# A change to a kernel

A Trainium2 kernel in Tile for eight cores. Each change is traced through the code before it is run; then its result is given, and at the end why.

## The reference

~~~python
import numpy as np
import jax
import jax.numpy as jnp
def _softmax(x, axis=-1):
    return jax.nn.softmax(x, axis=axis)
def _gelu(x):
    return jax.nn.gelu(x, approximate=True)
def _silu(x):
    return jax.nn.silu(x)
def _sigmoid(x):
    return jax.nn.sigmoid(x)
def _layernorm(x, axis=-1, eps=1e-05):
    m = jnp.mean(x, axis=axis, keepdims=True)
    v = jnp.var(x, axis=axis, keepdims=True)
    return (x - m) / jnp.sqrt(v + eps)
def _scatter_add(tgt, idx, src, axis=0):
    return tgt.at[idx].add(src)
def _segment_sum(src, seg, n):
    return jax.ops.segment_sum(src, seg, n)
kernel_name = 'mk_rec_standalone_d1_rec_r8_078547'
def setup_float32(seed: int=0):
    np.random.seed(seed)
    _w = jnp.asarray
    def _rec_inputs():
        import jax
        import jax.numpy as jnp
        _rk = jax.random.key(0)
        r_inputs = -4.11716e-05 + 1 * jax.random.normal(jax.random.fold_in(_rk, 1), (2048, 64, 256), jnp.float32)
        return r_inputs
    r_inputs = _rec_inputs()
    def _L0_rec_setup():
        import jax, jax.numpy as jnp
        import numpy as np
        B, N, D = (1024, 64, 256)
        key = jax.random.key(0)
        inputs = jax.random.normal(key, (B, N, D), dtype=jnp.float32)
        return {'inputs': inputs}
    _L0_rec_all = _L0_rec_setup()
    _L0_rec_in = {k: v for k, v in _L0_rec_all.items() if k in ()}
    del _L0_rec_all
    return {'r_inputs': r_inputs}
def reference_float32(r_inputs):
    import jax
    import jax.numpy as jnp
    def _L0_rec_ref(inputs):
        import jax, jax.numpy as jnp
        import numpy as np
        B, N, D = (1024, 64, 256)
        Z = jnp.einsum('bnd,bmd->bnm', inputs, inputs)
        n = inputs.shape[1]
        li, lj = jnp.tril_indices(n, k=-1)
        return Z[:, li, lj]
    y = _L0_rec_ref(r_inputs)
    return y
_drawn_inputs = setup_float32
def setup_float32(seed=0):
    import zlib
    import numpy as np
    out = dict(_drawn_inputs(seed))
    spreads = {}
    factors = {}
    for name, (base, spread) in spreads.items():
        noise = np.random.default_rng([zlib.crc32(name.encode()), seed]).standard_normal(out[name].shape)
        drawn = base * np.exp(spread * noise) if base else spread * noise
        out[name] = jnp.asarray(drawn.astype(out[name].dtype))
    for name, factor in factors.items():
        out[name] = (out[name] * factor).astype(out[name].dtype)
    return out
def setup_inputs():
    return {k: jnp.asarray(v).astype(jnp.bfloat16) for k, v in setup_float32(0).items()}
def reference(**inputs):
    out = reference_float32(**{k: v.astype(jnp.float32) for k, v in inputs.items()})
    return jax.tree.map(lambda v: v.astype(jnp.bfloat16), out)
~~~

## The kernel

This version passes the check below.

~~~python
import numpy as np
from concourse import mybir
import concourse.bass as bass
from concourse.ordered_engine_set import OrderedEngineSet
from concourse.libnrt import PhysicalAddress, get_dma_mask_from_physical, logical_to_physical_core_id
BF = mybir.dt.bfloat16
F32 = mybir.dt.float32
SP = mybir.EngineType.SP
PE = mybir.EngineType.PE
POOL = mybir.EngineType.Pool
NB = 9
NU = 2 * NB - 1
OWN0 = 112 * NU
OWN_U = 9
OWN_B = (OWN_U + 1) // 2
PARTS = [(2 * k, 2 * k + 2, 0, 112) for k in range(5)] + [(10, 11, 0, 112), (11, 12, 0, 112)]
PARTS += [(12, 14, 64, 112), (12, 14, 0, 64), (14, 16, 64, 112), (14, 15, 0, 64), (15, 16, 0, 64)]
PARTS += [(16, 17, 64, 112), (16, 17, 0, 64)]
RING = 6
FILL = 12
AHEAD = 4
EDGES = [0, 276, 861, 1431, 2016]
HSEG = 195
HORD = [2, 0, 1]
CW = 3 * HSEG
def input_shard_spec():
    return {}
def _segments():
    segs = [[] for _ in range(4)]
    for i in range(1, 64):
        o = i * (i - 1) // 2
        j = 0
        while j < i:
            cg = max(c for c in range(4) if EDGES[c] <= o + j)
            h, e0 = divmod(o + j - EDGES[cg], HSEG)
            e = min(i, EDGES[cg] + (h + 1) * HSEG - o, EDGES[cg + 1] - o)
            segs[cg].append((cg, h, e0, i, j, e))
            j = e
    for t in segs:
        t.sort(key=lambda v: HORD.index(v[1]))
    order, busy = [], [0.0] * 4
    while any(segs):
        cg = min((c for c in range(4) if segs[c]), key=lambda c: busy[c])
        v = segs[cg].pop(0)
        busy[cg] += max(25.0, 2 * (v[5] - v[4]) * 0.52)
        order.append(v)
    last = [max(n for n, v in enumerate(order) if v[1] == h) for h in range(3)]
    return order, last
def _part(u, rank):
    slot = 16 * (7 - rank)
    return next(i for i, (u0, u1, p0, p1) in enumerate(PARTS) if u0 <= u < u1 and p0 <= slot < p1)
def _phys(arm, rank):
    return logical_to_physical_core_id(arm.logical - arm.logical % 8 + rank, arm.node_id_4, trn_type="TRN2")
def _split(mask, n):
    bits = [b for b in range(16) if mask >> b & 1]
    per = len(bits) // n
    return [sum(1 << b for b in bits[i * per : (i + 1) * per]) for i in range(n)]
def kernel(tc, ins, outs):
    nc = tc.nc
    x, out = ins["r_inputs"], outs[0]
    order, last_of = _segments()
    perm = [(n % 2) * 32 + n // 2 for n in range(64)]
    sel_np = np.zeros((128, 2, 64), np.float32)
    for c in range(2):
        for j in range(64):
            sel_np[c * 64 + perm[j], c, j] = 1.0
    sel_dram = nc.inline_tensor(sel_np.reshape(128, 128).astype(mybir.dt.np(BF)))
    pid = nc.sync.partition_id()
    others = pid != 0
    is0 = pid == 0
    with (
        tc.sbuf_pool(name="sb", bufs=1) as sb,
        tc.psum_pool(name="ps", bufs=1) as ps,
    ):
        sel = sb.tile([128, 2, 64], BF, name="sel")
        X = [sb.tile([128, 4, 512], BF, name=f"X{k}") for k in range(RING)]
        XT = [sb.tile([128, 4, 4, 2, 32, 2], BF, name=f"XT{k}") for k in range(2)]
        zs = sb.tile([128, 64, 2, 2, 4], BF, name="zs")
        ot = [sb.tile([128, 2, CW], BF, name=f"ot{k}") for k in range(NB)]
        land = [sb.tile([112, 2, 2016], BF, name=f"land{k}") for k in range(NB)]
        junk = sb.tile([128, 4], BF, name="junk")
        warm = sb.tile([128, 512], BF, name="warm")
        pg = [ps.tile([128, 4, 8, 64], F32, name=f"pg{k}") for k in range(2)]
        po = pg[1][:, 0:3].rearrange("p h (c e) m -> p h c (e m)", c=2)
        xl = [tc.alloc_semaphore(f"xl{j}") for j in range(2 * NU)]
        gsem, psem, osem = (tc.alloc_semaphore(n) for n in ("gsem", "psem", "osem"))
        tready = [[tc.alloc_semaphore(f"tready{h}{s}") for s in range(2)] for h in range(2)]
        zready = [tc.alloc_semaphore(f"zready{h}") for h in range(2)]
        vsem = tc.alloc_semaphore("vsem")
        wsem = tc.alloc_semaphore("wsem")
        ssem = tc.alloc_semaphore("ssem")
        done = {(osem, k + 2): [ot[k]] for k in range(NB - 2)}
        done[(osem, NB + 1)] = [ot[NB - 2]]
        done[(osem, NB + 3)] = [ot[NB - 1], sel, zs, warm, junk] + pg + X + XT
        with tc.tile_critical(done=done):
            nc.scalar.dma_start(out=sel[:].rearrange("p c j -> p (c j)"), in_=sel_dram[:]).then_inc(ssem, 16)
            nc.vector.memset(warm[:], 1.0).then_inc(wsem, 1)
            nc.vector.memset(pg[1][:, 0:3], 0.0).then_inc(vsem, NB)
            nc.vector.memset(junk[:, 0:1], 0.0).then_inc(zready[1], 1)
            nc.vector.memset(junk[:, 1:2], 0.0).then_inc(osem, 1)
            full = (nc.vector.partition_id() != 0) * 16
            for u in range(NU):
                for s2 in range(2):
                    nc.vector.wait_ge(xl[2 * u + s2], 16 if u < OWN_U else full)
                    if u >= 2:
                        nc.vector.wait_ge(gsem, 2 * (u - 2) + s2 + 1)
                    tin = X[u % RING][:].rearrange("p (c s) (h b e) -> p s c h b e", s=2, h=2, b=4)
                    tout = XT[u % 2][:].rearrange("p b (c s) h r e -> p s c h b (r e)", s=2)
                    nc.vector.transpose(tout[:, s2].bitcast(F32), tin[:, s2].bitcast(F32)).then_inc(tready[u % 2][s2], 1)
            for k in (NB - 2, NB - 1):
                if k == NB - 1:
                    nc.vector.wait_ge(gsem, 4 * NB - 2)
                    nc.vector.tensor_copy(
                        zs[:, :, 0, :, 2:4].rearrange("p m s g -> p g s m"), pg[0][:, 2:4, 0:2, :]
                    ).then_inc(vsem, 1)
                nc.vector.wait_ge(psem, 3 * k + 2)
                nc.vector.tensor_copy(
                    ot[k][:, :, HSEG * HORD[1] : HSEG * HORD[1] + HSEG], po[:, HORD[1], :, 0:HSEG]
                ).then_inc(osem, 1)
            def gram(half, s2):
                t = XT[half]
                for st in range(8):
                    cb, par = divmod(st, 2)
                    for c in range(2):
                        for g in range(4):
                            a = t[32 * g : 32 * g + 32, cb, 2 * c + s2, :, :, par].rearrange("p h r -> p (h r)")
                            mm = nc.tensor.matmul(
                                pg[half][64 * c : 64 * c + 64, g, s2, :], a, a,
                                start=(st == 0), stop=(st == 7),
                            )
                mm.then_inc(gsem, 1)
            def rows():
                for n, (cg, h, o, a, j0, j1) in enumerate(order):
                    mm = nc.tensor.matmul(
                        po[32 * cg : 32 * cg + 16, h, :, o : o + j1 - j0],
                        zs[:, perm[a]].rearrange("p a b c -> p (a b c)"),
                        sel[:, :, j0:j1],
                        start=True, stop=True,
                    )
                    if n in last_of:
                        mm.then_inc(psem, 1)
            nc.tensor.wait_ge(wsem, 1)
            for _ in range(FILL):
                nc.tensor.matmul(pg[0][:, 0], warm[:, 0:128], warm[:], start=True, stop=True)
            with nc.Fori(0, 2, engines=OrderedEngineSet([PE]), head_slot={PE: 0}) as turn, nc.tensor.If(turn > 0):
                nc.tensor.wait_ge(ssem, 16)
                with nc.tensor.Fori(1, NB + 1) as j:
                    nc.tensor.wait_ge(zready[0], j)
                    nc.tensor.matmul(pg[0][:, 0], warm[:, 0:128], warm[:], start=True, stop=True)
                    nc.tensor.wait_ge(tready[0][0], j)
                    gram(0, 0)
                    with nc.tensor.If(j > 1):
                        nc.tensor.wait_ge(zready[1], j)
                        nc.tensor.wait_ge(vsem, j)
                        rows()
                    nc.tensor.wait_ge(tready[0][1], j)
                    gram(0, 1)
                    with nc.tensor.If(j < NB):
                        nc.tensor.wait_ge(osem, j)
                        for s2 in range(2):
                            nc.tensor.wait_ge(tready[1][s2], j)
                            gram(1, s2)
            nc.tensor.wait_ge(zready[1], NB + 1)
            nc.tensor.wait_ge(vsem, NB + 1)
            rows()
            nc.scalar.wait_ge(wsem, 1)
            nc.scalar.copy(junk[:, 2:3], warm[:, 0:1]).then_inc(zready[0], 1)
            for k in range(NB):
                for h in range(2 if k < NB - 1 else 1):
                    g1 = 4 if k < NB - 1 else 2
                    nc.scalar.wait_ge(gsem, 4 * k + 2 * h + 2)
                    nc.scalar.copy(
                        zs[:, :, h, :, 0:g1].rearrange("p m s g -> p g s m"), pg[h][:, 0:g1, 0:2, :]
                    ).then_inc(zready[h if k < NB - 1 else 1], 1)
                for n, h in enumerate(HORD):
                    if k >= NB - 2 and n == 1:
                        continue
                    nc.scalar.wait_ge(psem, 3 * k + n + 1)
                    cp = nc.scalar.copy(ot[k][:, :, HSEG * h : HSEG * h + HSEG], po[:, h, :, 0:HSEG])
                cp.then_inc(osem, 1)
            def load(u, src, stride, flag):
                rows = src.rearrange("(c b) a d -> c b a d", b=stride)
                for s2 in range(2):
                    n = 2 * u + s2
                    if u >= RING:
                        nc.sync.wait_ge(tready[u % 2][s2], ((u - RING) // 2 + 1) * flag)
                    if n >= AHEAD:
                        nc.sync.wait_ge(xl[n - AHEAD], 16 * flag)
                    half = rows[:, 4 * s2 : 4 * s2 + 4].rearrange("c g (r h) d -> (g r) c (h d)", h=2)
                    dst = X[u % RING][:].rearrange("p (c s) f -> s p c f", s=2)
                    nc.sync.dma_start(out=dst[s2], in_=half).then_inc(xl[n], 16)
            with nc.sync.If(others):
                for u in range(NU):
                    load(u, x[bass.ds((7 - pid) * 16 + 112 * u, 16)], 8, others)
            with nc.sync.If(is0):
                for u in range(OWN_U):
                    k, h = divmod(u, 2)
                    w = 16 if u < OWN_U - 1 else 8
                    r = OWN0 + 32 * k + 8 * h
                    load(u, x[r : r + 2 * w], w, is0)
        with tc.collective(
            replica_groups=[list(range(8))], sems=len(PARTS), shared_outs=[l[:] for l in land]
        ) as cc:
            for arm in tc.SwitchCoreId([POOL]):
                rank = arm.logical % 8
                to = _phys(arm, 0)
                pa = PhysicalAddress.from_phys(to)
                if rank == 0:
                    cc.wait_entry_barrier(synchronizes=[])
                    bits = [get_dma_mask_from_physical(_phys(arm, r), to).bit_count() for r in range(8)]
                    for sem, (u0, u1, p0, p1) in zip(cc.sems, PARTS):
                        n = (u1 - u0) * sum(bits[r] for r in range(1, 8) if p0 <= 16 * (7 - r) < p1)
                        cc.wait_inc(sem, n, acquire=[land[u0 // 2][p0:p1, u0 % 2 : u0 % 2 + u1 - u0]])
                    continue
                masks = _split(get_dma_mask_from_physical(_phys(arm, rank), to), 8)
                for u in range(NU):
                    k, h = divmod(u, 2)
                    tr = []
                    for t, m in enumerate(masks):
                        c, p = divmod(2 * t, 8)
                        d = 16 * (7 - rank) + 8 * c + p
                        dst = land[k][d : d + 2, h]
                        sem = cc.sems[_part(u, rank)].sem
                        pieces = []
                        for cg in range(4):
                            e0, e1 = EDGES[cg : cg + 2]
                            q = 32 * cg + 8 * h + p
                            to_row = bass.Dst(dst[:, e0:e1], rid=pa.rid, pnc=pa.pnc, write_sem=sem)
                            pieces.append(([ot[k][q : q + 2, c, 0 : e1 - e0]], [to_row]))
                        tr.append(bass.RemoteDMATransfer(dma_engine_mask=m, pieces=pieces))
                    cc.remote_dma_fused(tr)
        with tc.manual_schedule(engines={SP}), tc.If(is0):
            for k, (u0, u1, p0, p1) in enumerate(PARTS):
                cuts = [(u0, u1, p0, p1)]
                if k == len(PARTS) - 1:
                    cuts = [(u0, u1, p0, 48), (u0, u1, 48, p1)]
                elif u1 - u0 == 2 and p0 == 0:
                    cuts = [(u0, u0 + 1, p0, p1), (u0 + 1, u1, p0, p1)]
                for a, b, p0, p1 in cuts:
                    rows = out[112 * a : 112 * b, :].rearrange("(h p) e -> p h e", p=112)
                    nc.sync.dma_start(out=rows[p0:p1], in_=land[a // 2][p0:p1, a % 2 : a % 2 + b - a])
                if k < OWN_B:
                    c, q = (2, 16) if 2 * k + 1 < OWN_U else (2, 8)
                    r = OWN0 + 32 * k
                    for cg in range(4):
                        e0, e1 = EDGES[cg : cg + 2]
                        nc.sync.dma_start(
                            out=out[r : r + c * q, e0:e1].rearrange("(c q) e -> q c e", c=c),
                            in_=ot[k][32 * cg : 32 * cg + q, :, 0 : e1 - e0],
                        )
~~~

## The check

Each version is built for the chip and then run in the instruction-level simulator with its race detector on. The run must end, and the outputs must be finite and agree with the reference within bounds. A version can fail by a data race, a semaphore race, a deadlock, NaN or inf, wrong values, a read of memory that it has not written, or a refusal by the build. The simulator fills memory that was never written with NaN and refuses most reads of bytes that still belong to an earlier tile. Tile gives a tile its slot at its first write; tiles of one tag take their slots in the order in which the code first writes them, while other ready work may be reordered; a deadlock over slots is found when the kernel is built.

## Change 1, to the kernel above

~~~diff
--- before.py
+++ after.py
@@ -9,13 +9,15 @@
 PE = mybir.EngineType.PE
 POOL = mybir.EngineType.Pool
 NB = 9
-NU = 2 * NB - 1
-OWN0 = 112 * NU
-OWN_U = 9
-OWN_B = (OWN_U + 1) // 2
-PARTS = [(2 * k, 2 * k + 2, 0, 112) for k in range(5)] + [(10, 11, 0, 112), (11, 12, 0, 112)]
+NU = 2 * NB
+LONE = 6
+OWN_U = 8
+OWN_B = OWN_U // 2
+OWN0 = 112 * (NU - 1) + 16
+PARTS = [(0, 2, 0, 112), (2, 4, 0, 112), (4, 6, 0, 112), (6, 7, 96, 112), (7, 8, 0, 112)]
+PARTS += [(8, 10, 0, 112), (10, 11, 0, 112), (11, 12, 0, 112)]
 PARTS += [(12, 14, 64, 112), (12, 14, 0, 64), (14, 16, 64, 112), (14, 15, 0, 64), (15, 16, 0, 64)]
-PARTS += [(16, 17, 64, 112), (16, 17, 0, 64)]
+PARTS += [(16, 18, 64, 112), (16, 17, 0, 64), (17, 18, 0, 64)]
 RING = 6
 FILL = 12
 AHEAD = 4
@@ -49,6 +51,8 @@
 def _part(u, rank):
     slot = 16 * (7 - rank)
     return next(i for i, (u0, u1, p0, p1) in enumerate(PARTS) if u0 <= u < u1 and p0 <= slot < p1)
+def _row(u):
+    return 112 * u if u < LONE else 112 * u - 96
 def _phys(arm, rank):
     return logical_to_physical_core_id(arm.logical - arm.logical % 8 + rank, arm.node_id_4, trn_type="TRN2")
 def _split(mask, n):
@@ -68,6 +72,7 @@
     pid = nc.sync.partition_id()
     others = pid != 0
     is0 = pid == 0
+    is1 = pid == 1
     with (
         tc.sbuf_pool(name="sb", bufs=1) as sb,
         tc.psum_pool(name="ps", bufs=1) as ps,
@@ -89,34 +94,32 @@
         vsem = tc.alloc_semaphore("vsem")
         wsem = tc.alloc_semaphore("wsem")
         ssem = tc.alloc_semaphore("ssem")
-        done = {(osem, k + 2): [ot[k]] for k in range(NB - 2)}
-        done[(osem, NB + 1)] = [ot[NB - 2]]
-        done[(osem, NB + 3)] = [ot[NB - 1], sel, zs, warm, junk] + pg + X + XT
+        done = {(osem, k + 2): [ot[k]] for k in range(NB - 1)}
+        done[(osem, NB + 2)] = [ot[NB - 1], sel, zs, warm, junk] + pg + X + XT
         with tc.tile_critical(done=done):
             nc.scalar.dma_start(out=sel[:].rearrange("p c j -> p (c j)"), in_=sel_dram[:]).then_inc(ssem, 16)
             nc.vector.memset(warm[:], 1.0).then_inc(wsem, 1)
             nc.vector.memset(pg[1][:, 0:3], 0.0).then_inc(vsem, NB)
             nc.vector.memset(junk[:, 0:1], 0.0).then_inc(zready[1], 1)
             nc.vector.memset(junk[:, 1:2], 0.0).then_inc(osem, 1)
-            full = (nc.vector.partition_id() != 0) * 16
+            vpid = nc.vector.partition_id()
+            full, lone = (vpid != 0) * 16, (vpid < 2) * 16
             for u in range(NU):
                 for s2 in range(2):
-                    nc.vector.wait_ge(xl[2 * u + s2], 16 if u < OWN_U else full)
+                    nc.vector.wait_ge(xl[2 * u + s2], lone if u == LONE else 16 if u < OWN_U else full)
                     if u >= 2:
                         nc.vector.wait_ge(gsem, 2 * (u - 2) + s2 + 1)
                     tin = X[u % RING][:].rearrange("p (c s) (h b e) -> p s c h b e", s=2, h=2, b=4)
                     tout = XT[u % 2][:].rearrange("p b (c s) h r e -> p s c h b (r e)", s=2)
                     nc.vector.transpose(tout[:, s2].bitcast(F32), tin[:, s2].bitcast(F32)).then_inc(tready[u % 2][s2], 1)
-            for k in (NB - 2, NB - 1):
-                if k == NB - 1:
-                    nc.vector.wait_ge(gsem, 4 * NB - 2)
-                    nc.vector.tensor_copy(
-                        zs[:, :, 0, :, 2:4].rearrange("p m s g -> p g s m"), pg[0][:, 2:4, 0:2, :]
-                    ).then_inc(vsem, 1)
-                nc.vector.wait_ge(psem, 3 * k + 2)
-                nc.vector.tensor_copy(
-                    ot[k][:, :, HSEG * HORD[1] : HSEG * HORD[1] + HSEG], po[:, HORD[1], :, 0:HSEG]
-                ).then_inc(osem, 1)
+            def evacuate(copy, g0, g1, s2):
+                return copy(zs[:, :, 1, s2, g0:g1].rearrange("p m g -> p g m"), pg[1][:, g0:g1, s2, :])
+            nc.vector.wait_ge(gsem, 4 * NB)
+            evacuate(nc.vector.tensor_copy, 2, 4, 1).then_inc(vsem, 1)
+            nc.vector.wait_ge(psem, 3 * NB - 1)
+            nc.vector.tensor_copy(
+                ot[NB - 1][:, :, HSEG * HORD[1] : HSEG * HORD[1] + HSEG], po[:, HORD[1], :, 0:HSEG]
+            ).then_inc(osem, 1)
             def gram(half, s2):
                 t = XT[half]
                 for st in range(8):
@@ -146,7 +149,6 @@
                 nc.tensor.wait_ge(ssem, 16)
                 with nc.tensor.Fori(1, NB + 1) as j:
                     nc.tensor.wait_ge(zready[0], j)
-                    nc.tensor.matmul(pg[0][:, 0], warm[:, 0:128], warm[:], start=True, stop=True)
                     nc.tensor.wait_ge(tready[0][0], j)
                     gram(0, 0)
                     with nc.tensor.If(j > 1):
@@ -155,11 +157,11 @@
                         rows()
                     nc.tensor.wait_ge(tready[0][1], j)
                     gram(0, 1)
-                    with nc.tensor.If(j < NB):
-                        nc.tensor.wait_ge(osem, j)
-                        for s2 in range(2):
-                            nc.tensor.wait_ge(tready[1][s2], j)
-                            gram(1, s2)
+                    nc.tensor.matmul(pg[1][:, 3], warm[:, 0:128], warm[:], start=True, stop=True)
+                    nc.tensor.wait_ge(osem, j)
+                    for s2 in range(2):
+                        nc.tensor.wait_ge(tready[1][s2], j)
+                        gram(1, s2)
             nc.tensor.wait_ge(zready[1], NB + 1)
             nc.tensor.wait_ge(vsem, NB + 1)
             rows()
@@ -167,37 +169,46 @@
             nc.scalar.copy(junk[:, 2:3], warm[:, 0:1]).then_inc(zready[0], 1)
             for k in range(NB):
                 for h in range(2 if k < NB - 1 else 1):
-                    g1 = 4 if k < NB - 1 else 2
                     nc.scalar.wait_ge(gsem, 4 * k + 2 * h + 2)
                     nc.scalar.copy(
-                        zs[:, :, h, :, 0:g1].rearrange("p m s g -> p g s m"), pg[h][:, 0:g1, 0:2, :]
-                    ).then_inc(zready[h if k < NB - 1 else 1], 1)
+                        zs[:, :, h].rearrange("p m s g -> p g s m"), pg[h][:, :, 0:2, :]
+                    ).then_inc(zready[h], 1)
+                if k == NB - 1:
+                    nc.scalar.wait_ge(gsem, 4 * NB - 1)
+                    evacuate(nc.scalar.copy, 0, 4, 0)
+                    nc.scalar.wait_ge(gsem, 4 * NB)
+                    evacuate(nc.scalar.copy, 0, 2, 1).then_inc(zready[1], 1)
                 for n, h in enumerate(HORD):
-                    if k >= NB - 2 and n == 1:
+                    if k == NB - 1 and n == 1:
                         continue
                     nc.scalar.wait_ge(psem, 3 * k + n + 1)
                     cp = nc.scalar.copy(ot[k][:, :, HSEG * h : HSEG * h + HSEG], po[:, h, :, 0:HSEG])
                 cp.then_inc(osem, 1)
-            def load(u, src, stride, flag):
-                rows = src.rearrange("(c b) a d -> c b a d", b=stride)
+            def load(u, rows, flag):
                 for s2 in range(2):
                     n = 2 * u + s2
                     if u >= RING:
                         nc.sync.wait_ge(tready[u % 2][s2], ((u - RING) // 2 + 1) * flag)
                     if n >= AHEAD:
-                        nc.sync.wait_ge(xl[n - AHEAD], 16 * flag)
+                        lone = flag is others and (n - AHEAD) // 2 == LONE
+                        nc.sync.wait_ge(xl[n - AHEAD], 16 * (is1 if lone else flag))
                     half = rows[:, 4 * s2 : 4 * s2 + 4].rearrange("c g (r h) d -> (g r) c (h d)", h=2)
                     dst = X[u % RING][:].rearrange("p (c s) f -> s p c f", s=2)
                     nc.sync.dma_start(out=dst[s2], in_=half).then_inc(xl[n], 16)
             with nc.sync.If(others):
                 for u in range(NU):
-                    load(u, x[bass.ds((7 - pid) * 16 + 112 * u, 16)], 8, others)
+                    r = bass.ds((7 - pid) * 16 + _row(u), 16) if u != LONE else slice(_row(u) + 96, _row(u) + 112)
+                    rows = x[r].rearrange("(c b) a d -> c b a d", b=8)
+                    if u != LONE:
+                        load(u, rows, others)
+                        continue
+                    with nc.sync.If(is1):
+                        load(u, rows, is1)
             with nc.sync.If(is0):
                 for u in range(OWN_U):
                     k, h = divmod(u, 2)
-                    w = 16 if u < OWN_U - 1 else 8
-                    r = OWN0 + 32 * k + 8 * h
-                    load(u, x[r : r + 2 * w], w, is0)
+                    rows = x[OWN0 + 32 * k : OWN0 + 32 * k + 32].rearrange("(c b) a d -> c b a d", b=16)
+                    load(u, rows[:, 8 * h : 8 * h + 8], is0)
         with tc.collective(
             replica_groups=[list(range(8))], sems=len(PARTS), shared_outs=[l[:] for l in land]
         ) as cc:
@@ -214,6 +225,8 @@
                     continue
                 masks = _split(get_dma_mask_from_physical(_phys(arm, rank), to), 8)
                 for u in range(NU):
+                    if u == LONE and rank != 1:
+                        continue
                     k, h = divmod(u, 2)
                     tr = []
                     for t, m in enumerate(masks):
@@ -237,14 +250,13 @@
                 elif u1 - u0 == 2 and p0 == 0:
                     cuts = [(u0, u0 + 1, p0, p1), (u0 + 1, u1, p0, p1)]
                 for a, b, p0, p1 in cuts:
-                    rows = out[112 * a : 112 * b, :].rearrange("(h p) e -> p h e", p=112)
+                    rows = out[_row(a) : _row(a) + 112 * (b - a), :].rearrange("(h p) e -> p h e", p=112)
                     nc.sync.dma_start(out=rows[p0:p1], in_=land[a // 2][p0:p1, a % 2 : a % 2 + b - a])
                 if k < OWN_B:
-                    c, q = (2, 16) if 2 * k + 1 < OWN_U else (2, 8)
                     r = OWN0 + 32 * k
                     for cg in range(4):
                         e0, e1 = EDGES[cg : cg + 2]
                         nc.sync.dma_start(
-                            out=out[r : r + c * q, e0:e1].rearrange("(c q) e -> q c e", c=c),
-                            in_=ot[k][32 * cg : 32 * cg + q, :, 0 : e1 - e0],
+                            out=out[r : r + 32, e0:e1].rearrange("(c q) e -> q c e", c=2),
+                            in_=ot[k][32 * cg : 32 * cg + 16, :, 0 : e1 - e0],
                         )
~~~

### Trace

1. The hunks in order.
   - Constants: `NU = 18`, `LONE = 6`, `OWN_U = 8`, `OWN_B = 4`, `OWN0 = 112*17+16 = 1920`; `PARTS` goes from 14 to 16 entries.
   - New `_row(u)`, `is1`, `vpid`, `lone`; `xl` grows from 34 to 36 semaphores.
   - `done`: `ot[k]` at `osem` k+2 for k=0..7, the rest at 11.
   - Vector tail: one PSUM read of `pg[1]`, one `ot[8]` copy.
   - PE: the warm matmul moves to `pg[1][:, 3]`; `gram(1, s2)` runs on all nine trips.
   - Scalar tail: `pg[1]` is evacuated in pieces on k=8.
   - Loads, sends and stores follow the lone unit.

2. Do the rows still tile 0..2047? `_row(5)=560` covers 560..671. The lone unit loads `_row(6)+96 = 672` to 687. `_row(7)=688`, and `_row(17)=1808` ends at 1919. `OWN0=1920` plus 4*32 gives 2048. Every row is covered once.

3. Parts. Rank 1 has slot 96, and `(6, 7, 96, 112)` counts rank 1 only; the other ranks `continue` at `u == LONE`. Its store takes `out[576:688]` rows 96..111, which is 672..687. Two-unit parts (0,2), (2,4), (4,6), (8,10), (12,14), (14,16) and (16,18) never contain unit 6, so `_row(a)` plus 112 per unit is right. `land[3][0:96, 0]` is never written, and no part reads it.

4. Core 0 loads. The slice `rows[:, 8*h : 8*h+8]` with `b=16` names rows 16c+8h+b, the rows the former offset view named. The store sends `ot[k][32cg+q, c]` to row 16c+q, and partition q is 8h+4s+g from the `zs` column order. These agree.

5. Can ranks 2..7 hang or read unwritten bytes on the unloaded unit 6? `lone` is 0 there, so the vector wait passes and the transpose reads `X[0]`, which holds unit 0. For n=16,17 the load waits on `xl[12]`, `xl[13]` for `16 * is1`, which is 0 there and 16 on rank 1. Unit 12 reuses `X[0]` after `tready[0] >= 4`, meaning units 0, 2, 4 and 6 have been transposed. Unit 17 needs `tready[1] >= 6`, through unit 11 in slot 5. On core 0, units 8..17 reread slots filled by units 2..7. No hang, no unwritten read.

6. Counts. `osem`: the memset gives 1 and k=0..7 bring it to 9; PE at j=9 waits for 9, so batch 7 is out of `po`. Then scalar and vector each add one on k=8, making 11 as `done` expects. `zready[1]`: 1, plus eight h=1 copies, plus the last evacuate, is 10. `vsem`: 9+1 is 10. The last `rows()` waits for 10 and 10. The unsignalled scalar copies of `zs[:, :, 0]` and of half 0 sit ahead of the signalled one on ScalarE, whose queue the Trainium skill's PSUM page calls strict FIFO. That page also says engine-attached increments fire on instruction completion.

7. Moved warm matmul. `pg[1][:, 3]` is a whole 2 KiB bank, outside `po` (banks 0..2 of `pg[1]`). Its last reader is the scalar h=1 copy of batch j-2. For j=2 and later `zready[1] >= j` is awaited before `rows()`, ahead of this matmul; at j=1 there is no reader. The operands `warm` and F32 PSUM are legal. At j=9 it precedes gram(1,0), hence also `gsem` 35. Closed by `nc.tensor.wait_ge(zready[1], j)`.

8. Could the new vector and scalar reads of `zs` targets disturb earlier `rows()`? Batch 7's `rows()` runs at j=9 before `gram(0, 1)`, and scalar's k=8 writes wait for `gsem >= 34`. PE finishes matmuls in program order, so `zs` is free.

9. Now the split evacuation of `pg[1]`. The tile is `[128, 4, 8, 64]` F32, so index g is one bank (8*64*4 = 2048 bytes) and s2 picks columns inside that bank: s2=0 is bytes 0..255, s2=1 is bytes 256..511. `gram(1, s2)` writes `pg[half][64*c : 64*c+64, g, s2, :]` for c in 0..1 and g in 0..3, so each half touches all four banks in all four quadrants.

10. At j=9 `gsem` stands at 34 after `gram(0, 1)`, 35 after `gram(1, 0)`, 36 after `gram(1, 1)`. Scalar runs `nc.scalar.wait_ge(gsem, 4 * NB - 1)`, that is 35, then `evacuate(nc.scalar.copy, 0, 4, 0)`, which reads `pg[1][:, 0:4, 0, :]`: banks 0..3, all partitions. What holds PE off? After incrementing to 35, PE waits only for `tready[1][1] >= 9` and then issues the 64 matmuls of `gram(1, 1)` into those same banks. No wait on PE refers to the scalar copy.

11. Do they overlap in time? Unit 17's second transpose waits for `gsem >= 2*15+2 = 32` and its load. On core 0 `full` is 0, so that transpose depends on `gsem` 32, reached at j=8, well ahead of `gsem` 35. PE then runs straight into `gram(1, 1)`. With 64 matmuls at no less than about 25 ns, that is over 1.5 µs, while the scalar copy of 256 elements starts on 35. They overlap on core 0; elsewhere a late load could separate them, but nothing orders them.

12. Different columns do not excuse it. The Trainium skill's PSUM page says a TensorE write and a ScalarE read in one bank and quadrant at once collide even at disjoint columns, raising `PSUM_COLLISION`. The previous version waited for both halves of a Gram before reading and split engines by g, so by bank.

13. A second place: vector, on `gsem >= 36`, reads banks 2..3 at s2=1, with no wait on the scalar copy of half 0 over banks 0..3. If scalar starts late, two readers share a bank. That is possible rather than certain, since scalar usually finishes during `gram(1, 1)`. The signalled scalar piece (banks 0..1) against vector (banks 2..3) is disjoint.

14. The last `rows()` overwrites `po` only after both evacuations signal. Whether 16 collective semaphores fit is not decided by the printed lines.

15. Weighing: the row map, parts, semaphore counts and lone unit close. The scalar read of `pg[1]` half 0 against PE's `gram(1, 1)` in the same banks is unordered and, on core 0, concurrent; it ranks above the vector/scalar pair. The forecast is a PSUM bank conflict flagged as a data race. The remaining doubt is whether the detector compares banks rather than bytes.

Verdict before the run: it fails with a data race (chance of passing: 23 in 100).

### Result

The version failed with a data race.

~~~text
concourse.bass_interp.WorkerRaceCondition: Worker process crashed during simulation: 1 (exit code 1), 2 (exit code 1), 3 (exit code 1), 4 (exit code 1), 5 (exit code 1), 6 (exit code 1), 7 (exit code 1), 8 (exit code 1)
Worker 1 raised bass_rust.PsumBankConflict: PSUM bank conflict (core 0): Activation READ(pg1_134) and the earlier PE WRITE(pg1_134) both use PSUM bank 4, partitions 0-31, and nothing orders them: the earlier instruction is PE instruction #2822 and engine Activation is only synchronized with PE instructions through #2813. Two engines may not access one 2048-byte PSUM bank within the same 32-partition quadrant at the same time, reads included and whether or not their bytes overlap (here partitions 0-63 on PE and 0-127 on Activation): the bank is one single-ported RAM per partition and the hardwa [cut]
Prior Instruction I-569 :  PE Matmult out=[dt.float32@pg1_134_set+64:[[2048, 64], [1, 64]]] in=[dt.bfloat16@XT1_111_set+129:[[2048, 32], [2, 64]], dt.bfloat16@XT1_111_set+129:[[2048, 32], [2, 64]]] start_tensor_calc=False stop_tensor_calc=False tile_size=(32, 64) tile_position=(0, 0)  layer=timed_kernel
Current Instruction I-787 : ACT TensorCopy wait:S[gsem]>=35 out=[dt.bfloat16@zs_112_set+8:[[1024, 128], [1, 4], [16, 64]]] in=[dt.float32@pg1_134_set:[[2048, 128], [512, 4], [1, 64]]]  layer=timed_kernel
Prior Instruction Traceback:
File "kernel.py", line 164, in kernel
gram(1, s2)
File "kernel.py", line 130, in gram
mm = nc.tensor.matmul(
~~~

## Trying a fix

Step 10 found it. The message's Activation READ waiting `S[gsem]>=35` is `evacuate(nc.scalar.copy, 0, 4, 0)`; PE #2822 is a `gram(1, s2)` matmul, beyond synchronized #2813, in bank 4. Waiting for 36 and splitting by g also cures step 13's reader pair. The message is cut.

~~~diff
--- before.py
+++ after.py
@@ -113,8 +113,8 @@
                     tout = XT[u % 2][:].rearrange("p b (c s) h r e -> p s c h b (r e)", s=2)
                     nc.vector.transpose(tout[:, s2].bitcast(F32), tin[:, s2].bitcast(F32)).then_inc(tready[u % 2][s2], 1)
-            def evacuate(copy, g0, g1, s2):
-                return copy(zs[:, :, 1, s2, g0:g1].rearrange("p m g -> p g m"), pg[1][:, g0:g1, s2, :])
+            def evacuate(copy, g0, g1):
+                return copy(zs[:, :, 1, :, g0:g1].rearrange("p m s g -> p g s m"), pg[1][:, g0:g1, 0:2, :])
             nc.vector.wait_ge(gsem, 4 * NB)
-            evacuate(nc.vector.tensor_copy, 2, 4, 1).then_inc(vsem, 1)
+            evacuate(nc.vector.tensor_copy, 2, 4).then_inc(vsem, 1)
             nc.vector.wait_ge(psem, 3 * NB - 1)
             nc.vector.tensor_copy(
@@ -175,8 +175,6 @@
                     ).then_inc(zready[h], 1)
                 if k == NB - 1:
-                    nc.scalar.wait_ge(gsem, 4 * NB - 1)
-                    evacuate(nc.scalar.copy, 0, 4, 0)
                     nc.scalar.wait_ge(gsem, 4 * NB)
-                    evacuate(nc.scalar.copy, 0, 2, 1).then_inc(zready[1], 1)
+                    evacuate(nc.scalar.copy, 0, 2).then_inc(zready[1], 1)
                 for n, h in enumerate(HORD):
                     if k == NB - 1 and n == 1:
~~~

At `gsem` 36 both last Grams are complete; ScalarE reads banks 0 and 1 of `pg[1]`, VectorE banks 2 and 3, and the last `rows()` waits for both. Each engine still signals once, so `zready[1]` and `vsem` reach 10, and the four-dimensional copies have the form the earlier version used. All of `zs` half 1 is written. The main risk is a fault hidden behind the first, in the lone unit or the collective's 16 semaphores; a pass is likely. Chance of passing: 85 in 100.

The patched version passed the check.

The pass confirms that no unordered bank pair is left in the simulator; the patched version was not run on a chip. The patch cures the fault, and step 13's pair goes too, because ScalarE now evacuates only banks 0 and 1 of the last Gram in `pg[1]`; its later reads of `po` wait for `psem`. Given up is only the early copy of half 0, which could overlap `gram(1, 1)`; the split over two engines stays.

## Why change 1 failed

The rule that decides the case is on the Trainium skill's PSUM page: two engines may not use one bank and quadrant at once, even at disjoint bytes. Before the change, both last readers of `pg[0]` waited for `gsem` 34, after both halves, and split by g. A chip could be harmed too: that page measures such collisions as error 1004 with wrong data in the read; no chip run is shown (not run).

The trace in hindsight. The forecast before the run was right, and for the right cause; steps 10 to 12 decided it.

Step 11's "no less than about 25 ns" is not a bound here: it is the floor for small matmuls that follow one another through the array, and these matmuls go to different row and column tiles, which can start much closer together. So the 1.5 µs does not prove that the two accesses overlap; the missing order of step 10 does not rest on it.

One remark in step 6 is false: on k=8 the scalar copy of `zs[:, :, 0]` is not unsignalled, since its `.then_inc(zready[h], 1)` raises `zready[0]`. Of ScalarE's copies into `zs` there, only that of half 0 of `pg[1]` carries no increment. The last `rows()` does not wait on `zready[0]`, so the step still rests on ScalarE's queue order, and its counts hold.

Step 13's pair was unordered in the failing version; no message shows it (not run), and the patched version lacks it. The message settles step 15's doubt: the detector compares banks. The patched version's pass in the simulator also supports steps 2 to 5, the counts of step 6, and that the 16 semaphores of step 14 fit.

To carry over. When an evacuation of a PSUM tile is split so that one part starts before the whole is computed, check which index selects the 2 KiB bank: a split along columns inside a bank needs an order between the reader and the matmuls still writing that bank in a 32-partition quadrant that the reader touches, and between two engines that read the same bank and quadrant.
